# A change to a kernel

A Trainium2 kernel in raw Bass. Each change is traced through the code before it is run; then its result is given, and at the end why.

## The inputs

From the reference program:

~~~python
kernel_name = 'mk_gnn_preln_d1_gnn_r16_14283c'
_drawn_inputs = setup_inputs
def setup_inputs(seed: int=0):
    np.random.seed(seed)
    _w = jnp.asarray
    def _rec_inputs():
        import jax
        import jax.numpy as jnp
        _gk = jax.random.key(seed)
        x = -0.000202 + 1 * jax.random.normal(jax.random.fold_in(_gk, 1), (6250, 128), jnp.float32)
        src = jax.random.randint(jax.random.fold_in(_gk, 2), (200000,), 0, 6250, jnp.int32)
        dst = jnp.minimum((6250 * jax.random.uniform(jax.random.fold_in(_gk, 3), (200000,)) ** 2.0).astype(jnp.int32), 99999)
        _o = jnp.argsort(dst, stable=True)
        src = src[_o]
        dst = dst[_o]
        return (x, src, dst)
    x, src, dst = _rec_inputs()
    def _L0_gnn_setup():
        import jax, jax.numpy as jnp
        import numpy as np
        N = 3125
        E = 50000
        DIN = 128
        H = 256
        DOUT = 128
        NEG_SLOPE = 0.01
        def _lin(key, din, dout):
            return jax.random.normal(key, (din, dout), jnp.float32) * (1.0 / np.sqrt(din))
        def _sage_conv(x, src, dst, Wl, bl, Wr):
            agg = jax.ops.segment_max(x[src], dst, num_segments=x.shape[0])
            agg = jnp.where(jnp.isfinite(agg), agg, 0.0)
            return agg @ Wl + bl + x @ Wr
        key = jax.random.key(seed)
        ks = jax.random.split(key, 10)
        return {'x': jax.random.normal(ks[0], (N, DIN), jnp.float32), 'edge_index': jax.random.randint(ks[1], (2, E), 0, N, dtype=jnp.int64), 'Wl1': _lin(ks[2], DIN, H), 'bl1': jnp.zeros((H,), jnp.float32), 'Wr1': _lin(ks[3], DIN, H), 'Wl2': _lin(ks[4], H, H), 'bl2': jnp.zeros((H,), jnp.float32), 'Wr2': _lin(ks[5], H, H), 'Wl3': _lin(ks[6], H, DOUT), 'bl3': jnp.zeros((DOUT,), jnp.float32), 'Wr3': _lin(ks[7], H, DOUT)}
    _L0_gnn_all = _L0_gnn_setup()
    _L0_gnn_in = {k: v for k, v in _L0_gnn_all.items() if k in ('Wl1', 'bl1', 'Wr1', 'Wl2', 'bl2', 'Wr2', 'Wl3', 'bl3', 'Wr3')}
    del _L0_gnn_all
    return {'x': x, 'src': src, 'dst': dst, 'L0_gnn_Wl1': _L0_gnn_in['Wl1'], 'L0_gnn_bl1': _L0_gnn_in['bl1'], 'L0_gnn_Wr1': _L0_gnn_in['Wr1'], 'L0_gnn_Wl2': _L0_gnn_in['Wl2'], 'L0_gnn_bl2': _L0_gnn_in['bl2'], 'L0_gnn_Wr2': _L0_gnn_in['Wr2'], 'L0_gnn_Wl3': _L0_gnn_in['Wl3'], 'L0_gnn_bl3': _L0_gnn_in['bl3'], 'L0_gnn_Wr3': _L0_gnn_in['Wr3']}
def setup_inputs(seed=0):
    import zlib
    import numpy as np
    out = dict(_drawn_inputs(seed))
    spreads = {'L0_gnn_bl1': (0.0, 0.27), 'L0_gnn_bl2': (0.0, 0.1), 'L0_gnn_bl3': (0.0, 0.285)}
    factors = {}
    for name, (base, spread) in spreads.items():
        noise = np.random.default_rng([zlib.crc32(name.encode()), seed]).standard_normal(out[name].shape)
        drawn = base * np.exp(spread * noise) if base else spread * noise
        out[name] = jnp.asarray(drawn.astype(out[name].dtype))
    for name, factor in factors.items():
        out[name] = (out[name] * factor).astype(out[name].dtype)
    return out
~~~

## The kernel

This version passes the check below. Parts that the changes do not touch are left out, as marked.

~~~python
from contextlib import ExitStack
import concourse.bass as bass
from concourse import mybir
ALU = mybir.AluOpType
ACT = mybir.ActivationFunctionType
AXIS = mybir.AxisListType
F32 = mybir.dt.float32
BF16 = mybir.dt.bfloat16
I32 = mybir.dt.int32
U32 = mybir.dt.uint32
P = 128
LANE_BITS = 7
BLOCKS = 9
BLOCK_COLS = 6
RING_COLS = BLOCKS * BLOCK_COLS
TAIL_TILES = 10
STORES = 5
BANKS = 3
STEP_PAIRS = RING_COLS // 2
BLOCK_PAIRS = BLOCK_COLS // 2
PRIMED = BANKS
ACT_TILES = 8
DMA = 16
LOWEST = -3.4028234663852886e38
TOP_EXPONENT = 0x7F000000
SLOPE = 0.01
EPS = 1e-5
NO_NODE = 1 << 20
def gnn_program(nc, x, src, dst, weights, out):
    NODES, F_IN = x.shape
    COLS = src.shape[1]
    TILES = NODES // P
    STEPS = -(-COLS // RING_COLS)
    LAST = COLS - (STEPS - 1) * RING_COLS
    TAIL_STEPS = TILES // TAIL_TILES
    PAIRS = TILES // 2
    assert TILES % TAIL_TILES == 0
    assert PAIRS < STEPS
    shapes = [wl.shape for wl, _, _ in weights]
    F_MAX = max(max(s) for s in shapes)
    KC_MAX = F_MAX // P
    LOG_ROWS = P * COLS + 1
    SCANS = COLS + 1
    LAST_PAIRS = -(-LAST // 2)
    LIFTS = (STEPS - 1) * STEP_PAIRS + LAST_PAIRS
    STAGED = STEPS * BLOCKS
    assert STEP_PAIRS % BANKS == 0 and BLOCK_COLS % 2 == 0
    assert TILES % 2 == 0 and PAIRS % STORES == 0 and TILES < LAST
    def width(b, last):
        return max(0, min(BLOCK_COLS, LAST - b * BLOCK_COLS)) if last else BLOCK_COLS
    def used_blocks(last):
        return [b for b in range(BLOCKS) if width(b, last)]
    def pairs_before(b, last):
        return min(b * BLOCK_PAIRS, LAST_PAIRS) if last else b * BLOCK_PAIRS
    LANDED = [DMA * ((STEPS - 1) * BLOCK_COLS + width(b, True)) for b in range(BLOCKS)]
    LOGGED = [DMA * (STEPS - 1 + (width(b, True) > 0)) for b in range(BLOCKS)]
    tables = [nc.dram_tensor(f"features_{l}", (NODES, s[0]), F32).ap() for l, s in enumerate(shapes)]
    widths = sorted({s[0] for s in shapes})
    logs = {w: nc.dram_tensor(f"running_max_log_{w}", (LOG_ROWS, w), F32).ap() for w in widths}
    with ExitStack() as ctx:
        def sb(name, shape, dt=F32):
            return ctx.enter_context(nc.sbuf_tensor(name, shape, dt))
        def ps(name, shape, dt=F32):
            return ctx.enter_context(nc.psum_tensor(name, shape, dt))
        def sem(name):
            return ctx.enter_context(nc.semaphore(name))
        ring = sb("ring", [P, RING_COLS * F_MAX])
# ... lines 68 to 70 left out
        HOT = P + TILES
        HOT_WORDS = RING_COLS * HOT // 2
        assert second >= TILES * F_IN and second + max(TILES * F_IN, HOT_WORDS) <= RING_COLS * F_MAX
        hot = ring[:, second:second + HOT_WORDS].bitcast(BF16).rearrange("p (c h) -> p c h", h=HOT)
        own = sb("own", [P, TILES * F_MAX])
        src_t = sb("src_t", [P, STEPS * RING_COLS], I32)
        dst_t = sb("dst_t", [P, COLS], I32)
        restart = sb("restart", [P, COLS])
        dst_lane = sb("dst_lane", [P, COLS], BF16)
        dst_tile = sb("dst_tile", [P, COLS], BF16)
        index_stage = sb("index_stage", [P, BLOCKS, BLOCK_COLS], I32)
# ... lines 82 to 91 left out
        ident = sb("ident", [P, P])
# ... lines 93 to 112 left out
        ends = sb("ends", [P, TILES])
# ... lines 114 to 120 left out
        carry_scan = sb("carry_scan", [P, KC_MAX, P])
        incoming = sb("incoming", [P, KC_MAX, P])
        patch = sb("patch", [P, F_MAX])
        turn_ps = [ps(f"turn_ps{b}", [P, 512]) for b in range(3)]
        mm_ps = [ps(f"mm_ps{b}", [P, 512]) for b in range(3)]
        hist_ps = turn_ps[2]
        carry_ps = ps("carry_ps", [P, 512])
        back_ps = ps("back_ps", [P, 512])
        scan_ps = [mm_ps[2], carry_ps, back_ps]
        lane_ps = turn_ps[1][:, 0:P]
        x_loaded = [sem(f"x_loaded{s}") for s in range(TAIL_STEPS)]
        edges_loaded, weights_loaded = sem("edges_loaded"), sem("weights_loaded")
# ... lines 133 to 136 left out
        h0_done, h0_stored, empty_stored = sem("h0_done"), sem("h0_stored"), sem("empty_stored")
        join_diag, join_spread = sem("join_diag"), sem("join_spread")
        index_staged, gathers_open = sem("index_staged"), sem("gathers_open")
        landed = [sem(f"landed{b}") for b in range(BLOCKS)]
        scan_done = sem("scan_done")
        logged = [sem(f"logged{b}") for b in range(BLOCKS)]
        lifted = sem("lifted")
        hot_ready, hot_used = sem("hot_ready"), [sem(f"hot_used{b}") for b in range(BLOCKS)]
        count_ready, count_spread, ends_step = sem("count_ready"), sem("count_spread"), sem("ends_step")
        in_loaded = [sem(f"in_loaded{b}") for b in range(2)]
# ... lines 147 to 149 left out
            sem("carry_turned"), sem("join_step"), sem("incoming_ready"), sem("incoming_turned"))
        patch_landed, patched, patch_stored = sem("patch_landed"), sem("patched"), sem("patch_stored")
        ends_open = sem("ends_open")
        end_landed = [sem(f"end_landed{t}") for t in range(TILES)]
        agg_turned, mask_done, guard_open, agg_done = (
            sem("agg_turned"), sem("mask_done"), sem("guard_open"), sem("agg_done"))
        z_ready, sum_done, scaled, leaked, h_done = (
            sem("z_ready"), sem("sum_done"), sem("scaled"), sem("leaked"), sem("h_done"))
        agg_zeroed = sem("agg_zeroed")
        h_stored = [sem(f"h_stored{k}") for k in range(STORES)]
        residual_loaded = sem("residual_loaded")
        BINS = NODES + 1
        SLOTS = BINS + P
        next_row = nc.dram_tensor("sort_next_row", (SLOTS, 1), F32).ap()
        sorted_src = nc.dram_tensor("sorted_src", (P * COLS, 1), I32).ap()
        sorted_dst = nc.dram_tensor("sorted_dst", (P * COLS, 1), I32).ap()
# ... lines 166 to 171 left out
        order_checked, order_summed, unsorted_known = (
            sem("order_checked"), sem("order_summed"), sem("unsorted_known"))
# ... lines 174 to 180 left out
        LAYERS = len(shapes)
        CONSTS = 14
        PREP = 14
        ENDS = 7
        N_WEIGHTS = 3 * LAYERS * DMA
        PER_OUT = PAIRS // STORES * DMA
        def log_block(l, step, b, columns):
            w = shapes[l][0]
            body = logs[w][0:P * COLS, :].rearrange("(p c) f -> p (c f)", p=P)
            return body[:, bass.ds((step * BLOCKS + b) * (BLOCK_COLS * w), columns * w)]
        block = ctx.enter_context(nc.Block())
        @block.gpsimd
        def _(pool):
# ... lines 194 to 247 left out
            for l, (w, _n) in enumerate(shapes):
# ... lines 249 to 253 left out
                def gather(i, first, last):
                    for b in used_blocks(last):
                        pool.wait_ge(index_staged, i * BLOCKS + (STAGED * l + b + 1))
                        if not first:
                            pool.wait_ge(logged[b], i * DMA + LOGGED[b] * l)
                        pool.sem_inc(gathers_open, 1)
                        for u in range(width(b, last)):
                            c = b * BLOCK_COLS + u
                            pool.indirect_dma_start(
                                ring[:, c * w:(c + 1) * w], None, tables[l],
                                bass.IndirectOffsetOnAxis(
                                    ap=index_stage[:, b, u:u + 1].bitcast(U32), axis=0),
                            ).then_inc(landed[b], DMA)
# ... lines 267 to 269 left out
                    gather(i, False, False)
                gather(STEPS - 1, False, True)
                for b in range(BLOCKS):
                    pool.wait_ge(logged[b], LOGGED[b] * (l + 1))
                pool.wait_ge(prep_done, PREP)
                pool.indirect_dma_start(
                    patch[:, 0:w], None, logs[w],
# ... lines 277 to 287 left out
                for t in range(TILES):
                    pool.indirect_dma_start(
                        ring[:, t * w:(t + 1) * w], None, logs[w],
                        bass.IndirectOffsetOnAxis(ap=end_row[:, t:t + 1].bitcast(U32), axis=0),
                    ).then_inc(end_landed[t], DMA)
        @block.vector
        def _(dve):
            dve.memset(ones[:, :], 1.0).then_inc(const_done, 1)
            dve.memset(eps[:, :], EPS).then_inc(const_done, 1)
            dve.memset(zero_tiles[:, :], 0.0).then_inc(const_done, 1)
            if COLS < STEPS * RING_COLS:
# ... lines 299 to 401 left out
                dve.wait_ge(sort_done, 6 * DMA)
            def stage_first_step():
                for b in range(BLOCKS):
                    dve.tensor_copy(index_stage[:, b, :], src_t[:, b * BLOCK_COLS:(b + 1) * BLOCK_COLS]
                                    ).then_inc(index_staged, 1)
            stage_first_step()
            dve.tensor_scalar(restart[:, :].bitcast(I32), dst_t[:, :], P - 1, None,
                              ALU.bitwise_and).then_inc(prep_done, 1)
            dve.wait_ge(prep_done, 1)
            dve.tensor_copy(dst_lane[:, :], restart[:, :].bitcast(I32)).then_inc(prep_done, 1)
# ... lines 412 to 414 left out
            dve.wait_ge(prep_done, 3)
            dve.tensor_copy(dst_tile[:, :], restart[:, :].bitcast(I32)).then_inc(prep_done, 1)
            dve.tensor_copy(cols[:, 0:1], dst_t[:, 0:1]).then_inc(prep_done, 1)
            dve.wait_ge(prep_done, 5)
            dve.tensor_scalar(restart[:, :], dst_t[:, :], cols[:, 0:1], None, ALU.is_equal).then_inc(prep_done, 1)
            dve.tensor_tensor(cols[:, 2:3], dst_t[:, 0:1], prev_last[:, :], ALU.is_equal).then_inc(prep_done, 1)
            dve.wait_ge(prep_done, 7)
# ... lines 422 to 437 left out
            for l, (w, n) in enumerate(shapes):
                kc = w // P
                def slot(c):
                    return scan_ps[c // 2 % BANKS][:, c % 2 * w:(c % 2 + 1) * w]
                def make_hot(i, b, wd):
                    dve.wait_ge(hot_used[b], i + 1)
                    at = bass.ds(i * RING_COLS + b * BLOCK_COLS, wd)
                    cols_b = slice(b * BLOCK_COLS, b * BLOCK_COLS + wd)
                    dve.tensor_tensor(hot[:, cols_b, 0:P],
                                      lane_ps.unsqueeze(1).to_broadcast([P, wd, P]),
                                      dst_lane[:, at].unsqueeze(2).to_broadcast([P, wd, P]),
                                      ALU.is_equal).then_inc(hot_ready, 1)
                    dve.tensor_tensor(hot[:, cols_b, P:HOT],
                                      lane_ps[:, 0:TILES].unsqueeze(1).to_broadcast([P, wd, TILES]),
                                      dst_tile[:, at].unsqueeze(2).to_broadcast([P, wd, TILES]),
                                      ALU.is_equal).then_inc(hot_ready, 1)
                def scan_step(i, last):
                    for b in used_blocks(last):
                        if l == 0:
                            make_hot(i, b, width(b, last))
                        dve.wait_ge(landed[b], i * (DMA * BLOCK_COLS) + (LANDED[b] * l + DMA * width(b, last)))
                        for u in range(width(b, last)):
                            c = b * BLOCK_COLS + u
                            if c % 2 == 0:
                                dve.wait_ge(lifted, i * STEP_PAIRS + (LIFTS * l + c // 2 + 1))
                            dve.wait_ge(scan_done, i * RING_COLS + (SCANS * l + c + 1))
                            dve.scalar_tensor_tensor(
                                out=slot(c), in0=slot(c - 1 if c else RING_COLS - 1),
                                scalar=restart[:, bass.ds(i * RING_COLS + c, 1)],
                                in1=ring[:, c * w:(c + 1) * w], op0=ALU.add, op1=ALU.max).then_inc(scan_done, 1)
                dve.wait_ge(const_done, CONSTS)
                if l == 0:
                    dve.wait_ge(h0_stored, DMA * TAIL_STEPS)
                else:
                    dve.wait_ge(lifted, LIFTS * l + PRIMED)
                dve.memset(slot(RING_COLS - 1), 0.0).then_inc(scan_done, 1)
                with dve.Fori(0, STEPS - 1) as i:
                    scan_step(i, False)
                scan_step(STEPS - 1, True)
                if l == 0:
                    dve.wait_ge(count_ready, 1)
                    dve.tensor_copy(count[:, :], hist_ps[:, 0:TILES]).then_inc(ends_step, 1)
# ... lines 480 to 510 left out
                def mask(q):
                    b = q % 3
                    dve.wait_ge(agg_turned, PAIRS * l + q + 1)
                    dve.tensor_scalar(finite[b][:, 0:2 * w], turn_ps[b][:, 0:2 * w].bitcast(I32),
                                      TOP_EXPONENT, TOP_EXPONENT, ALU.bitwise_and, ALU.bitwise_xor
                                      ).then_inc(mask_done, 1)
# ... lines 517 to 523 left out
                def add_own(q):
                    b = q % 3
                    dve.wait_ge(z_ready, PAIRS * l + q + 1)
                    dve.tensor_tensor(z_sum[b][:, 0:2 * n], mm_ps[b][:, 0:2 * n],
                                      own[:, q * 2 * n:(q + 1) * 2 * n], ALU.add).then_inc(sum_done, 1)
# ... lines 529 to 562 left out
        def _(pe):
            for b in range(BLOCKS):
                pe.sem_inc(hot_used[b], 1)
            pe.wait_ge(order_checked, 3)
            pe.matmul(back_ps[:, 0:1], ones[:, :], cols[:, 5:6], start=True, stop=True).then_inc(order_summed, 1)
            pe.wait_ge(join_diag, 2)
            for f in range(2):
                mm = pe.matmul(carry_ps[:, f * P:(f + 1) * P], ones[:, :], diag[:, f, :],
                               start=True, stop=True)
            mm.then_inc(join_spread, 1)
            pe.wait_ge(weights_loaded, N_WEIGHTS)
            for l, (w, n) in enumerate(shapes):
# ... lines 575 to 581 left out
                def own_project(j, p):
                    pe.wait_ge(in_copied, j * 2 + (TILES * l + p + 1))
                    for c in range(kc):
                        pe.matmul(mm_ps[p][:, 0:n], h_turned[p][:, c, :], wr_sb[l][:, c, :],
                                  start=(c == 0), stop=False)
                    pe.matmul(mm_ps[p][:, 0:n], ones[0:1, :], b_sb[l][:, :],
                              start=False, stop=True).then_inc(own_mm, 1)
                def own_pair(j):
                    for p in range(2):
                        own_turn(j, p)
                        own_project(j, p)
                def histogram(i, b, last):
                    pe.wait_ge(hot_ready, i * (2 * BLOCKS) + 2 * (b + 1))
                    for u in range(width(b, last)):
                        c = b * BLOCK_COLS + u
                        mm = pe.matmul(hist_ps[:, 0:TILES], hot[:, c, 0:P], hot[:, c, P:HOT],
                                       start=False, stop=False, skip_group_check=True)
                    mm.then_inc(hot_used[b], 1)
# ... lines 600 to 622 left out
                else:
                    with pe.Fori(0, PAIRS) as i:
                        own_pair(i)
                pe.wait_ge(lifted, LIFTS * (l + 1) + PRIMED)
                for c in range(kc):
                    turn = pe.transpose(carry_ps[:, c * P:(c + 1) * P],
                                        ring[:, (LAST - 1) * w + c * P:(LAST - 1) * w + (c + 1) * P], ident[:, :])
# ... lines 630 to 634 left out
                def turn_pair(q):
                    b = q % 3
                    if q >= 3:
                        pe.wait_ge(agg_done, PAIRS * l + q - 2)
                    for t in range(2):
                        k = 2 * q + t
                        pe.wait_ge(end_landed[k], DMA * (l + 1))
                        for c in range(kc):
                            turn = pe.transpose(turn_ps[b][:, t * w + c * P:t * w + (c + 1) * P],
                                                ring[:, k * w + c * P:k * w + (c + 1) * P], ident[:, :])
                    turn.then_inc(agg_turned, 1)
# ... lines 646 to 665 left out
        def _(act):
            def deviation(s):
                t = slice(s * TAIL_TILES, (s + 1) * TAIL_TILES)
                act.wait_ge(var_done, TAIL_TILES * (s + 1))
                nc.scalar.activation(std[:, t], mean_var[:, t, 1], ACT.Sqrt, bias=eps[:, 0:1]).then_inc(std_done, 1)
            act.sem_inc(lifted, PRIMED)
            act.wait_ge(const_done, CONSTS)
            deviation(0)
            for s in range(TAIL_STEPS):
# ... lines 675 to 682 left out
            for l, (w, n) in enumerate(shapes):
# ... lines 684 to 688 left out
                if l == LAYERS - 1:
                    act.dma_start(own[:, TILES * n:TILES * (n + F_IN)].rearrange("p (t f) -> p t f", f=F_IN),
                                  x.rearrange("(t p) f -> p t f", p=P)).then_inc(residual_loaded, DMA)
                def load(tile, p):
                    act.dma_start(h_in[p][:, 0:w], tables[l][bass.ds(tile * P, P), :]).then_inc(in_loaded[p], DMA)
                def lift(i, b, last):
                    for j in range(pairs_before(b, last), pairs_before(b + 1, last)):
                        c, wd = 2 * j, min(2, LAST - 2 * j) if last else 2
                        act.wait_ge(scan_done, i * RING_COLS + (SCANS * l + 1 + min(c + wd + 1, LAST if last else 1 << 20)))
                        nc.scalar.activation(ring[:, c * w:(c + wd) * w], scan_ps[j % BANKS][:, 0:wd * w],
                                             ACT.Copy).then_inc(lifted, 1)
                def stage(i, b, last):
                    if last:
                        if l < LAYERS - 1:
                            nc.scalar.activation(index_stage[:, b, :],
                                                 src_t[:, b * BLOCK_COLS:(b + 1) * BLOCK_COLS],
                                                 ACT.Copy).then_inc(index_staged, 1)
                    else:
                        nc.scalar.activation(
                            index_stage[:, b, :],
                            src_t[:, bass.ds(i * RING_COLS + (RING_COLS + b * BLOCK_COLS), BLOCK_COLS)],
                            ACT.Copy).then_inc(index_staged, 1)
                def keep_turned(j, p, more):
                    act.wait_ge(in_turned, j * 2 + (TILES * l + p + 1))
                    nc.scalar.activation(h_turned[p][:, :, :].rearrange("p c m -> p (c m)")[:, 0:w],
                                         turn_ps[0][:, 0:w], ACT.Copy).then_inc(in_copied, 1)
                    if more:
                        load(j * 2 + (p + 2), p)
                def keep_own(j, p):
                    act.wait_ge(own_mm, j * 2 + (TILES * l + p + 1))
                    act.wait_ge(weights_loaded, N_WEIGHTS)
                    nc.scalar.activation(own[:, bass.ds(j * (2 * n) + p * n, n)], mm_ps[p][:, 0:n],
                                         ACT.Copy).then_inc(own_done, 1)
                def lift_step(i, last, own_tiles, more):
                    for b in used_blocks(last):
                        lift(i, b, last)
                        stage(i, b, last)
                        if own_tiles and b in (0, 4):
                            keep_turned(i, b // 4, more)
                        elif own_tiles and b in (2, 6):
                            keep_own(i, b // 4)
                load(0, 0)
                load(1, 1)
                with act.Fori(0, PAIRS - 1) as i:
                    lift_step(i, False, True, True)
                lift_step(PAIRS - 1, False, True, False)
                if STEPS - 1 > PAIRS:
                    with act.Fori(PAIRS, STEPS - 1) as i:
                        lift_step(i, False, False, False)
                lift_step(STEPS - 1, True, False, False)
                for q in range(PAIRS):
                    b = q % 3
                    act.wait_ge(z_ready, PAIRS * l + q + 1)
# ... lines 742 to 744 left out
                                         scale=SLOPE).then_inc(scaled, 1)
        @block.sync
        def _(sp):
            x_rows = x.rearrange("(t p) f -> p t f", p=P)
            h0_rows = tables[0].rearrange("(t p) f -> p t f", p=P)
            for s in range(TAIL_STEPS):
                t = slice(s * TAIL_TILES, (s + 1) * TAIL_TILES)
                sp.dma_start(x_all[:, t, :], x_rows[:, t, :]).then_inc(x_loaded[s], DMA)
                if s == 0:
                    sp.dma_start(dst_t[:, :], dst).then_inc(edges_loaded, DMA)
                    with nc.allow_non_contiguous_dma(reason="one word of each partition's run of edges"):
                        sp.dma_start(prev_last[1:P, :], dst[0:P - 1, COLS - 1:COLS]).then_inc(edges_loaded, DMA)
            sp.dma_start(src_t[:, 0:COLS], src).then_inc(edges_loaded, DMA)
            for l, (wl, bl, wr) in enumerate(weights):
                sp.dma_start(wr_sb[l][:, :, :], wr.rearrange("(c p) n -> p c n", p=P)).then_inc(weights_loaded, DMA)
                sp.dma_start(wl_sb[l][:, :, :], wl.rearrange("(c p) n -> p c n", p=P)).then_inc(weights_loaded, DMA)
                sp.dma_start(b_sb[l][:, :], bl.rearrange("(a n) -> a n", a=1)).then_inc(weights_loaded, DMA)
            sp.wait_ge(const_done, CONSTS)
            for w in widths:
                sp.dma_start(logs[w][P * COLS:LOG_ROWS, :], empty_row[:, 0:w]).then_inc(empty_stored, DMA)
            for s in range(TAIL_STEPS):
                t = slice(s * TAIL_TILES, (s + 1) * TAIL_TILES)
                sp.wait_ge(h0_done, ACT_TILES * (s + 1))
                sp.wait_ge(h0_rest_done, s + 1)
                sp.dma_start(h0_rows[:, t, :], h0_all[:, t, :]).then_inc(h0_stored, DMA)
            for l, (w, n) in enumerate(shapes):
                def log_step(i, last):
                    for b in used_blocks(last):
                        c, columns = b * BLOCK_COLS, width(b, last)
                        sp.wait_ge(lifted, i * STEP_PAIRS + (LIFTS * l + PRIMED + pairs_before(b + 1, last)))
                        sp.dma_start(log_block(l, i, b, columns), ring[:, c * w:(c + columns) * w]
                                     ).then_inc(logged[b], DMA)
                with sp.Fori(0, STEPS - 1) as i:
                    log_step(i, False)
                log_step(STEPS - 1, True)
                made = tables[l + 1] if l < LAYERS - 1 else out
                for q in range(PAIRS):
                    sp.wait_ge(h_done, PAIRS * l + q + 1)
                    rows = made[q * 2 * P:(q + 1) * 2 * P, :]
                    sp.dma_start(rows.rearrange("(t p) f -> p t f", p=P),
                                 h_out[q % STORES][:, 0:2 * n].rearrange("p (t f) -> p t f", f=n)
                                 ).then_inc(h_stored[q % STORES], DMA)
            for b in range(STORES):
                sp.wait_ge(h_stored[b], PER_OUT * LAYERS)
def kernel(**inputs):
    import numpy as np
    import concourse.bacc as bacc
    from concourse.bass_utils import run_bass_kernel_spmd
    x = np.ascontiguousarray(inputs["x"])
    nodes, features = x.shape
    edges = inputs["src"].shape[0]
    group = P * TAIL_TILES
    rows = -(-nodes // group) * group
    cols = -(-edges // P)
    def filled(a, size, fill):
        whole = np.full(size, fill, a.dtype)
        whole[:a.shape[0]] = a
        return whole.reshape(P, -1)
    x_rows = np.zeros((rows, features), x.dtype)
    x_rows[:nodes] = x
    arrays = {
        "x": x_rows,
        "src": filled(np.asarray(inputs["src"]), P * cols, 0),
        "dst": filled(np.asarray(inputs["dst"]), P * cols, NO_NODE),
    }
    layers = [f"L0_gnn_{part}{l}" for l in (1, 2, 3) for part in ("Wl", "bl", "Wr")]
    for name in layers:
        arrays[name] = np.ascontiguousarray(inputs[name])
    nc = bacc.Bacc("TRN2", target_bir_lowering=False, num_devices=1)
    given = {
        name: nc.dram_tensor(name, a.shape, mybir.dt.from_np(a.dtype), kind="ExternalInput").ap()
        for name, a in arrays.items()
    }
    out = nc.dram_tensor("out", (rows, arrays["L0_gnn_Wl3"].shape[1]), F32, kind="ExternalOutput").ap()
    weights = [tuple(given[name] for name in layers[3 * l:3 * l + 3]) for l in range(3)]
    gnn_program(nc, given["x"], given["src"], given["dst"], weights, out)
    r = run_bass_kernel_spmd(nc, [arrays], core_ids=[0])
    return r.results[0]["out"][:nodes]
~~~

## The check

Each version is built for the chip and then run in the instruction-level simulator with its race detector on. The run must end, and the outputs must be finite and agree with the reference within bounds. A version can fail by a data race, a semaphore race, a deadlock, NaN or inf, wrong values, a read of memory that it has not written, or a refusal by the build. The simulator fills memory that was never written with NaN and refuses most reads of bytes that still belong to an earlier tile.

## Change 1, to the kernel above

~~~diff
--- before.py
+++ after.py
@@ -10,15 +10,16 @@
 U32 = mybir.dt.uint32
 P = 128
 LANE_BITS = 7
-BLOCKS = 9
+BLOCKS = 10
 BLOCK_COLS = 6
-RING_COLS = BLOCKS * BLOCK_COLS
+ROW_COLS = 2
+POOL_COLS = BLOCKS * BLOCK_COLS
+RING_COLS = POOL_COLS + ROW_COLS
+ROWS_AT = (BLOCKS - 1) * BLOCK_COLS
+ROW_REGS = 16
 TAIL_TILES = 10
 STORES = 5
-BANKS = 3
-STEP_PAIRS = RING_COLS // 2
-BLOCK_PAIRS = BLOCK_COLS // 2
-PRIMED = BANKS
+PRIMED = BLOCK_COLS + ROW_COLS
 ACT_TILES = 8
 DMA = 16
 LOWEST = -3.4028234663852886e38
@@ -35,25 +36,25 @@
     TAIL_STEPS = TILES // TAIL_TILES
     PAIRS = TILES // 2
     assert TILES % TAIL_TILES == 0
-    assert PAIRS < STEPS
+    assert PAIRS == STEPS - 1 and P // ROW_REGS < BLOCKS
     shapes = [wl.shape for wl, _, _ in weights]
     F_MAX = max(max(s) for s in shapes)
     KC_MAX = F_MAX // P
     LOG_ROWS = P * COLS + 1
     SCANS = COLS + 1
-    LAST_PAIRS = -(-LAST // 2)
-    LIFTS = (STEPS - 1) * STEP_PAIRS + LAST_PAIRS
     STAGED = STEPS * BLOCKS
-    assert STEP_PAIRS % BANKS == 0 and BLOCK_COLS % 2 == 0
-    assert TILES % 2 == 0 and PAIRS % STORES == 0 and TILES < LAST
+    assert TILES % 2 == 0 and PAIRS % STORES == 0 and LAST <= ROWS_AT
     def width(b, last):
         return max(0, min(BLOCK_COLS, LAST - b * BLOCK_COLS)) if last else BLOCK_COLS
+    def first_col(b):
+        return b * BLOCK_COLS + (ROW_COLS if b == BLOCKS - 1 else 0)
+    def logged_cols(b, last):
+        return (ROWS_AT, BLOCK_COLS + ROW_COLS) if b == BLOCKS - 1 else (b * BLOCK_COLS, width(b, last))
     def used_blocks(last):
         return [b for b in range(BLOCKS) if width(b, last)]
-    def pairs_before(b, last):
-        return min(b * BLOCK_PAIRS, LAST_PAIRS) if last else b * BLOCK_PAIRS
     LANDED = [DMA * ((STEPS - 1) * BLOCK_COLS + width(b, True)) for b in range(BLOCKS)]
     LOGGED = [DMA * (STEPS - 1 + (width(b, True) > 0)) for b in range(BLOCKS)]
+    LOGGED_FROM = [DMA * (b == BLOCKS - 1) for b in range(BLOCKS)]
     tables = [nc.dram_tensor(f"features_{l}", (NODES, s[0]), F32).ap() for l, s in enumerate(shapes)]
     widths = sorted({s[0] for s in shapes})
     logs = {w: nc.dram_tensor(f"running_max_log_{w}", (LOG_ROWS, w), F32).ap() for w in widths}
@@ -121,12 +122,15 @@
         carry_scan = sb("carry_scan", [P, KC_MAX, P])
         incoming = sb("incoming", [P, KC_MAX, P])
         patch = sb("patch", [P, F_MAX])
+        row_in = [sb(f"row_in{e}", [P, F_MAX]) for e in range(ROW_COLS)]
+        row_cols = sb("row_cols", [P, STEPS * ROW_COLS])
+        row_list = sb("row_list", [STEPS * ROW_COLS, P], I32)
+        row_next = [sb(f"row_next{e}", [1, P], I32) for e in range(ROW_COLS)]
         turn_ps = [ps(f"turn_ps{b}", [P, 512]) for b in range(3)]
         mm_ps = [ps(f"mm_ps{b}", [P, 512]) for b in range(3)]
         hist_ps = turn_ps[2]
         carry_ps = ps("carry_ps", [P, 512])
         back_ps = ps("back_ps", [P, 512])
-        scan_ps = [mm_ps[2], carry_ps, back_ps]
         lane_ps = turn_ps[1][:, 0:P]
         x_loaded = [sem(f"x_loaded{s}") for s in range(TAIL_STEPS)]
         edges_loaded, weights_loaded = sem("edges_loaded"), sem("weights_loaded")
@@ -140,7 +144,11 @@
         landed = [sem(f"landed{b}") for b in range(BLOCKS)]
         scan_done = sem("scan_done")
         logged = [sem(f"logged{b}") for b in range(BLOCKS)]
-        lifted = sem("lifted")
+        row_cols_ready, rows_turned, row_list_made = sem("row_cols_ready"), sem("rows_turned"), sem("row_list_made")
+        row_list_stored = sem("row_list_stored")
+        row_list_loaded = [sem(f"row_list_loaded{e}") for e in range(ROW_COLS)]
+        rows_open = sem("rows_open")
+        rows_landed = [[sem(f"rows_landed{l}_{e}") for e in range(ROW_COLS)] for l in range(len(shapes))]
         hot_ready, hot_used = sem("hot_ready"), [sem(f"hot_used{b}") for b in range(BLOCKS)]
         count_ready, count_spread, ends_step = sem("count_ready"), sem("count_spread"), sem("ends_step")
         in_loaded = [sem(f"in_loaded{b}") for b in range(2)]
@@ -150,7 +158,7 @@
             sem("carry_turned"), sem("join_step"), sem("incoming_ready"), sem("incoming_turned"))
         patch_landed, patched, patch_stored = sem("patch_landed"), sem("patched"), sem("patch_stored")
         ends_open = sem("ends_open")
-        end_landed = [sem(f"end_landed{t}") for t in range(TILES)]
+        end_landed = [sem(f"end_landed{q}") for q in range(PAIRS)]
         agg_turned, mask_done, guard_open, agg_done = (
             sem("agg_turned"), sem("mask_done"), sem("guard_open"), sem("agg_done"))
         z_ready, sum_done, scaled, leaked, h_done = (
@@ -158,6 +166,7 @@
         agg_zeroed = sem("agg_zeroed")
         h_stored = [sem(f"h_stored{k}") for k in range(STORES)]
         residual_loaded = sem("residual_loaded")
+        row_lists = nc.dram_tensor("row_lists", (STEPS * ROW_COLS, P), I32).ap()
         BINS = NODES + 1
         SLOTS = BINS + P
         next_row = nc.dram_tensor("sort_next_row", (SLOTS, 1), F32).ap()
@@ -184,10 +193,23 @@
         ENDS = 7
         N_WEIGHTS = 3 * LAYERS * DMA
         PER_OUT = PAIRS // STORES * DMA
-        def log_block(l, step, b, columns):
+        def log_block(l, step, c, columns):
             w = shapes[l][0]
             body = logs[w][0:P * COLS, :].rearrange("(p c) f -> p (c f)", p=P)
-            return body[:, bass.ds((step * BLOCKS + b) * (BLOCK_COLS * w), columns * w)]
+            return body[:, bass.ds(step * (RING_COLS * w) + c * w, columns * w)]
+        ROW_LISTS = STEPS
+        FULL_ROWS = P * DMA
+        def list_step(engine, e, step, l):
+            engine.dma_start(row_next[e][:, :], row_lists[bass.ds(step * ROW_COLS + e, 1), :]
+                             ).then_inc(row_list_loaded[e], DMA)
+        def fetch_rows(engine, regs, e, g, l):
+            w = shapes[l][0]
+            engine.load(regs, row_next[e][0:1, g * ROW_REGS:(g + 1) * ROW_REGS])
+            for k in range(ROW_REGS):
+                p = g * ROW_REGS + k
+                node = engine.snap(regs[k], min_val=0, max_val=NODES - 1)
+                engine.dma_start(row_in[e][p:p + 1, 0:w], tables[l][bass.ds(node, 1), :]
+                                 ).then_inc(rows_landed[l][e], DMA)
         block = ctx.enter_context(nc.Block())
         @block.gpsimd
         def _(pool):
@@ -255,10 +277,12 @@
                     for b in used_blocks(last):
                         pool.wait_ge(index_staged, i * BLOCKS + (STAGED * l + b + 1))
                         if not first:
-                            pool.wait_ge(logged[b], i * DMA + LOGGED[b] * l)
+                            pool.wait_ge(logged[b], i * DMA + (LOGGED[b] * l + LOGGED_FROM[b]))
+                        if b == BLOCKS - 1:
+                            pool.wait_ge(logged[0], i * DMA + (LOGGED[0] * l + DMA))
                         pool.sem_inc(gathers_open, 1)
                         for u in range(width(b, last)):
-                            c = b * BLOCK_COLS + u
+                            c = first_col(b) + u
                             pool.indirect_dma_start(
                                 ring[:, c * w:(c + 1) * w], None, tables[l],
                                 bass.IndirectOffsetOnAxis(
@@ -270,7 +294,7 @@
                     gather(i, False, False)
                 gather(STEPS - 1, False, True)
                 for b in range(BLOCKS):
-                    pool.wait_ge(logged[b], LOGGED[b] * (l + 1))
+                    pool.wait_ge(logged[b], LOGGED[b] * (l + 1) + LOGGED_FROM[b])
                 pool.wait_ge(prep_done, PREP)
                 pool.indirect_dma_start(
                     patch[:, 0:w], None, logs[w],
@@ -289,9 +313,10 @@
                     pool.indirect_dma_start(
                         ring[:, t * w:(t + 1) * w], None, logs[w],
                         bass.IndirectOffsetOnAxis(ap=end_row[:, t:t + 1].bitcast(U32), axis=0),
-                    ).then_inc(end_landed[t], DMA)
+                    ).then_inc(end_landed[t // 2], DMA)
         @block.vector
         def _(dve):
+            dve.sem_inc(scan_done, PRIMED)
             dve.memset(ones[:, :], 1.0).then_inc(const_done, 1)
             dve.memset(eps[:, :], EPS).then_inc(const_done, 1)
             dve.memset(zero_tiles[:, :], 0.0).then_inc(const_done, 1)
@@ -402,9 +427,12 @@
                 dve.wait_ge(sort_done, 6 * DMA)
             def stage_first_step():
                 for b in range(BLOCKS):
-                    dve.tensor_copy(index_stage[:, b, :], src_t[:, b * BLOCK_COLS:(b + 1) * BLOCK_COLS]
+                    dve.tensor_copy(index_stage[:, b, :], src_t[:, first_col(b):first_col(b) + BLOCK_COLS]
                                     ).then_inc(index_staged, 1)
             stage_first_step()
+            dve.tensor_copy(row_cols[:, :].rearrange("p (s e) -> p s e", e=ROW_COLS),
+                            src_t[:, :].rearrange("p (s c) -> p s c", c=RING_COLS)[:, :, ROWS_AT:ROWS_AT + ROW_COLS]
+                            ).then_inc(row_cols_ready, 1)
             dve.tensor_scalar(restart[:, :].bitcast(I32), dst_t[:, :], P - 1, None,
                               ALU.bitwise_and).then_inc(prep_done, 1)
             dve.wait_ge(prep_done, 1)
@@ -415,6 +443,8 @@
             dve.wait_ge(prep_done, 3)
             dve.tensor_copy(dst_tile[:, :], restart[:, :].bitcast(I32)).then_inc(prep_done, 1)
             dve.tensor_copy(cols[:, 0:1], dst_t[:, 0:1]).then_inc(prep_done, 1)
+            dve.wait_ge(rows_turned, 1)
+            dve.tensor_copy(row_list[:, :], back_ps[0:STEPS * ROW_COLS, 0:P]).then_inc(row_list_made, 1)
             dve.wait_ge(prep_done, 5)
             dve.tensor_scalar(restart[:, :], dst_t[:, :], cols[:, 0:1], None, ALU.is_equal).then_inc(prep_done, 1)
             dve.tensor_tensor(cols[:, 2:3], dst_t[:, 0:1], prev_last[:, :], ALU.is_equal).then_inc(prep_done, 1)
@@ -438,11 +468,12 @@
             for l, (w, n) in enumerate(shapes):
                 kc = w // P
                 def slot(c):
-                    return scan_ps[c // 2 % BANKS][:, c % 2 * w:(c % 2 + 1) * w]
-                def make_hot(i, b, wd):
+                    return ring[:, c * w:(c + 1) * w]
+                def make_hot(i, b, last):
+                    c, wd = logged_cols(b, last)
                     dve.wait_ge(hot_used[b], i + 1)
-                    at = bass.ds(i * RING_COLS + b * BLOCK_COLS, wd)
-                    cols_b = slice(b * BLOCK_COLS, b * BLOCK_COLS + wd)
+                    at = bass.ds(i * RING_COLS + c, wd)
+                    cols_b = slice(c, c + wd)
                     dve.tensor_tensor(hot[:, cols_b, 0:P],
                                       lane_ps.unsqueeze(1).to_broadcast([P, wd, P]),
                                       dst_lane[:, at].unsqueeze(2).to_broadcast([P, wd, P]),
@@ -451,29 +482,42 @@
                                       lane_ps[:, 0:TILES].unsqueeze(1).to_broadcast([P, wd, TILES]),
                                       dst_tile[:, at].unsqueeze(2).to_broadcast([P, wd, TILES]),
                                       ALU.is_equal).then_inc(hot_ready, 1)
-                def scan_step(i, last):
+                def scan(i, c, rows):
+                    dve.wait_ge(scan_done, i * RING_COLS + (SCANS * l + PRIMED + c + 1))
+                    dve.scalar_tensor_tensor(
+                        out=slot(c), in0=slot(c - 1 if c else RING_COLS - 1),
+                        scalar=restart[:, bass.ds(i * RING_COLS + c, 1)],
+                        in1=rows, op0=ALU.add, op1=ALU.max).then_inc(scan_done, 1)
+                def stage(i, b):
+                    dve.tensor_copy(index_stage[:, b, :],
+                                    src_t[:, bass.ds(i * RING_COLS + (RING_COLS + first_col(b)), BLOCK_COLS)]
+                                    ).then_inc(index_staged, 1)
+                def scan_step(i, last, more):
                     for b in used_blocks(last):
                         if l == 0:
-                            make_hot(i, b, width(b, last))
+                            make_hot(i, b, last)
+                        if b == BLOCKS - 1:
+                            dve.wait_ge(logged[b], i * DMA + (LOGGED[b] * l + LOGGED_FROM[b]))
+                            for e in range(ROW_COLS):
+                                dve.wait_ge(rows_landed[l][e], i * FULL_ROWS + FULL_ROWS)
+                                scan(i, ROWS_AT + e, row_in[e][:, 0:w])
                         dve.wait_ge(landed[b], i * (DMA * BLOCK_COLS) + (LANDED[b] * l + DMA * width(b, last)))
+                        if more:
+                            stage(i, b)
                         for u in range(width(b, last)):
-                            c = b * BLOCK_COLS + u
-                            if c % 2 == 0:
-                                dve.wait_ge(lifted, i * STEP_PAIRS + (LIFTS * l + c // 2 + 1))
-                            dve.wait_ge(scan_done, i * RING_COLS + (SCANS * l + c + 1))
-                            dve.scalar_tensor_tensor(
-                                out=slot(c), in0=slot(c - 1 if c else RING_COLS - 1),
-                                scalar=restart[:, bass.ds(i * RING_COLS + c, 1)],
-                                in1=ring[:, c * w:(c + 1) * w], op0=ALU.add, op1=ALU.max).then_inc(scan_done, 1)
+                            scan(i, first_col(b) + u, slot(first_col(b) + u))
+                    if last and l < LAYERS - 1:
+                        for b in range(BLOCKS):
+                            dve.tensor_copy(index_stage[:, b, :],
+                                            src_t[:, first_col(b):first_col(b) + BLOCK_COLS]
+                                            ).then_inc(index_staged, 1)
                 dve.wait_ge(const_done, CONSTS)
                 if l == 0:
                     dve.wait_ge(h0_stored, DMA * TAIL_STEPS)
-                else:
-                    dve.wait_ge(lifted, LIFTS * l + PRIMED)
                 dve.memset(slot(RING_COLS - 1), 0.0).then_inc(scan_done, 1)
                 with dve.Fori(0, STEPS - 1) as i:
-                    scan_step(i, False)
-                scan_step(STEPS - 1, True)
+                    scan_step(i, False, True)
+                scan_step(STEPS - 1, True, False)
                 if l == 0:
                     dve.wait_ge(count_ready, 1)
                     dve.tensor_copy(count[:, :], hist_ps[:, 0:TILES]).then_inc(ends_step, 1)
@@ -563,8 +607,12 @@
         def _(pe):
             for b in range(BLOCKS):
                 pe.sem_inc(hot_used[b], 1)
+            pe.sem_inc(logged[BLOCKS - 1], LOGGED_FROM[BLOCKS - 1])
             pe.wait_ge(order_checked, 3)
             pe.matmul(back_ps[:, 0:1], ones[:, :], cols[:, 5:6], start=True, stop=True).then_inc(order_summed, 1)
+            pe.wait_ge(row_cols_ready, 1)
+            pe.wait_ge(unsorted_known, 1)
+            pe.transpose(back_ps[0:STEPS * ROW_COLS, 0:P], row_cols[:, :], ident[:, :]).then_inc(rows_turned, 1)
             pe.wait_ge(join_diag, 2)
             for f in range(2):
                 mm = pe.matmul(carry_ps[:, f * P:(f + 1) * P], ones[:, :], diag[:, f, :],
@@ -592,8 +640,8 @@
                         own_project(j, p)
                 def histogram(i, b, last):
                     pe.wait_ge(hot_ready, i * (2 * BLOCKS) + 2 * (b + 1))
-                    for u in range(width(b, last)):
-                        c = b * BLOCK_COLS + u
+                    first, columns = logged_cols(b, last)
+                    for c in range(first, first + columns):
                         mm = pe.matmul(hist_ps[:, 0:TILES], hot[:, c, 0:P], hot[:, c, P:HOT],
                                        start=False, stop=False, skip_group_check=True)
                     mm.then_inc(hot_used[b], 1)
@@ -623,7 +671,7 @@
                 else:
                     with pe.Fori(0, PAIRS) as i:
                         own_pair(i)
-                pe.wait_ge(lifted, LIFTS * (l + 1) + PRIMED)
+                pe.wait_ge(scan_done, SCANS * (l + 1) + PRIMED)
                 for c in range(kc):
                     turn = pe.transpose(carry_ps[:, c * P:(c + 1) * P],
                                         ring[:, (LAST - 1) * w + c * P:(LAST - 1) * w + (c + 1) * P], ident[:, :])
@@ -636,9 +684,9 @@
                     b = q % 3
                     if q >= 3:
                         pe.wait_ge(agg_done, PAIRS * l + q - 2)
+                    pe.wait_ge(end_landed[q], 2 * DMA * (l + 1))
                     for t in range(2):
                         k = 2 * q + t
-                        pe.wait_ge(end_landed[k], DMA * (l + 1))
                         for c in range(kc):
                             turn = pe.transpose(turn_ps[b][:, t * w + c * P:t * w + (c + 1) * P],
                                                 ring[:, k * w + c * P:k * w + (c + 1) * P], ident[:, :])
@@ -668,7 +716,7 @@
                 t = slice(s * TAIL_TILES, (s + 1) * TAIL_TILES)
                 act.wait_ge(var_done, TAIL_TILES * (s + 1))
                 nc.scalar.activation(std[:, t], mean_var[:, t, 1], ACT.Sqrt, bias=eps[:, 0:1]).then_inc(std_done, 1)
-            act.sem_inc(lifted, PRIMED)
+            regs = [act.alloc_register(f"act_row{k}") for k in range(ROW_REGS)]
             act.wait_ge(const_done, CONSTS)
             deviation(0)
             for s in range(TAIL_STEPS):
@@ -691,23 +739,6 @@
                                   x.rearrange("(t p) f -> p t f", p=P)).then_inc(residual_loaded, DMA)
                 def load(tile, p):
                     act.dma_start(h_in[p][:, 0:w], tables[l][bass.ds(tile * P, P), :]).then_inc(in_loaded[p], DMA)
-                def lift(i, b, last):
-                    for j in range(pairs_before(b, last), pairs_before(b + 1, last)):
-                        c, wd = 2 * j, min(2, LAST - 2 * j) if last else 2
-                        act.wait_ge(scan_done, i * RING_COLS + (SCANS * l + 1 + min(c + wd + 1, LAST if last else 1 << 20)))
-                        nc.scalar.activation(ring[:, c * w:(c + wd) * w], scan_ps[j % BANKS][:, 0:wd * w],
-                                             ACT.Copy).then_inc(lifted, 1)
-                def stage(i, b, last):
-                    if last:
-                        if l < LAYERS - 1:
-                            nc.scalar.activation(index_stage[:, b, :],
-                                                 src_t[:, b * BLOCK_COLS:(b + 1) * BLOCK_COLS],
-                                                 ACT.Copy).then_inc(index_staged, 1)
-                    else:
-                        nc.scalar.activation(
-                            index_stage[:, b, :],
-                            src_t[:, bass.ds(i * RING_COLS + (RING_COLS + b * BLOCK_COLS), BLOCK_COLS)],
-                            ACT.Copy).then_inc(index_staged, 1)
                 def keep_turned(j, p, more):
                     act.wait_ge(in_turned, j * 2 + (TILES * l + p + 1))
                     nc.scalar.activation(h_turned[p][:, :, :].rearrange("p c m -> p (c m)")[:, 0:w],
@@ -719,23 +750,27 @@
                     act.wait_ge(weights_loaded, N_WEIGHTS)
                     nc.scalar.activation(own[:, bass.ds(j * (2 * n) + p * n, n)], mm_ps[p][:, 0:n],
                                          ACT.Copy).then_inc(own_done, 1)
-                def lift_step(i, last, own_tiles, more):
-                    for b in used_blocks(last):
-                        lift(i, b, last)
-                        stage(i, b, last)
-                        if own_tiles and b in (0, 4):
-                            keep_turned(i, b // 4, more)
-                        elif own_tiles and b in (2, 6):
-                            keep_own(i, b // 4)
+                def rows_step(i, more):
+                    act.wait_ge(scan_done, i * RING_COLS + (SCANS * l + PRIMED + 1 - BLOCK_COLS))
+                    act.wait_ge(row_list_loaded[1], i * DMA + DMA * (ROW_LISTS * l + 1))
+                    act.sem_inc(rows_open, 1)
+                    for g in range(P // ROW_REGS):
+                        fetch_rows(act, regs, 1, g, l)
+                        if g in (1, 5):
+                            keep_turned(i, g // 4, more)
+                        elif g in (3, 7):
+                            keep_own(i, g // 4)
+                    list_step(act, 1, i + 1, l)
+                if l == 0:
+                    act.wait_ge(row_list_stored, DMA)
+                else:
+                    act.wait_ge(row_list_loaded[1], DMA * ROW_LISTS * l)
+                list_step(act, 1, 0, l)
                 load(0, 0)
                 load(1, 1)
-                with act.Fori(0, PAIRS - 1) as i:
-                    lift_step(i, False, True, True)
-                lift_step(PAIRS - 1, False, True, False)
-                if STEPS - 1 > PAIRS:
-                    with act.Fori(PAIRS, STEPS - 1) as i:
-                        lift_step(i, False, False, False)
-                lift_step(STEPS - 1, True, False, False)
+                with act.Fori(0, STEPS - 2) as i:
+                    rows_step(i, True)
+                rows_step(STEPS - 2, False)
                 for q in range(PAIRS):
                     b = q % 3
                     act.wait_ge(z_ready, PAIRS * l + q + 1)
@@ -745,6 +780,7 @@
                                          scale=SLOPE).then_inc(scaled, 1)
         @block.sync
         def _(sp):
+            regs = [sp.alloc_register(f"sp_row{k}") for k in range(ROW_REGS)]
             x_rows = x.rearrange("(t p) f -> p t f", p=P)
             h0_rows = tables[0].rearrange("(t p) f -> p t f", p=P)
             for s in range(TAIL_STEPS):
@@ -768,15 +804,35 @@
                 sp.wait_ge(h0_rest_done, s + 1)
                 sp.dma_start(h0_rows[:, t, :], h0_all[:, t, :]).then_inc(h0_stored, DMA)
             for l, (w, n) in enumerate(shapes):
-                def log_step(i, last):
-                    for b in used_blocks(last):
-                        c, columns = b * BLOCK_COLS, width(b, last)
-                        sp.wait_ge(lifted, i * STEP_PAIRS + (LIFTS * l + PRIMED + pairs_before(b + 1, last)))
-                        sp.dma_start(log_block(l, i, b, columns), ring[:, c * w:(c + columns) * w]
-                                     ).then_inc(logged[b], DMA)
+                def log(i, b, last):
+                    c, columns = logged_cols(b, last)
+                    read_by = c + columns + (b < (used_blocks(True)[-1] if last else BLOCKS - 1))
+                    sp.wait_ge(scan_done, i * RING_COLS + (SCANS * l + PRIMED + 1 + read_by))
+                    sp.dma_start(log_block(l, i, c, columns), ring[:, c * w:(c + columns) * w]
+                                 ).then_inc(logged[b], DMA)
+                def rows_step(i):
+                    sp.wait_ge(row_list_loaded[0], i * DMA + DMA * (ROW_LISTS * l + 1))
+                    sp.sem_inc(rows_open, 1)
+                    for b in range(BLOCKS):
+                        if b < P // ROW_REGS:
+                            fetch_rows(sp, regs, 0, b, l)
+                        if b == P // ROW_REGS - 1:
+                            list_step(sp, 0, i + 1, l)
+                        log(i, b, False)
+                if l == 0:
+                    sp.wait_ge(row_list_made, 1)
+                    sp.dma_start(row_lists, row_list[:, :]).then_inc(row_list_stored, DMA)
+                    sp.wait_ge(row_list_stored, DMA)
+                    sp.wait_ge(h0_stored, DMA * TAIL_STEPS)
+                else:
+                    sp.wait_ge(row_list_loaded[0], DMA * ROW_LISTS * l)
+                    for b in range(STORES):
+                        sp.wait_ge(h_stored[b], PER_OUT * l)
+                list_step(sp, 0, 0, l)
                 with sp.Fori(0, STEPS - 1) as i:
-                    log_step(i, False)
-                log_step(STEPS - 1, True)
+                    rows_step(i)
+                for b in used_blocks(True):
+                    log(STEPS - 1, b, True)
                 made = tables[l + 1] if l < LAYERS - 1 else out
                 for q in range(PAIRS):
                     sp.wait_ge(h_done, PAIRS * l + q + 1)
~~~

### Trace

**Step 1. The hunks in order.**
- Constants: BLOCKS 10, ROW_COLS 2, RING_COLS 62, ROWS_AT 54, PRIMED 8; BANKS and the pair constants go.
- Asserts: `PAIRS == STEPS - 1`, `LAST <= ROWS_AT`; `TILES < LAST` goes. `first_col`, `logged_cols` and LOGGED_FROM are new.
- Buffers: `row_in`, `row_cols`, `row_list`, `row_next` added; `scan_ps` removed.
- Semaphores: `lifted` removed; row semaphores added; `end_landed` is now one per pair.
- DRAM `row_lists`; helpers `list_step`, `fetch_rows`.
- Pool: block 9 gathers columns 56..61, with an extra wait on `logged[0]`.
- Vector: primes `scan_done`, builds row lists, scans in place in `ring`, stages indices.
- PE: transposes `row_cols` into `back_ps`; waits `scan_done` where it waited `lifted`.
- Act: lift and stage removed; fetches rows for e=1. SP: fetches rows for e=0, logs on `scan_done`.

**Step 2. Shapes.** NODES is 6400, TILES 50, PAIRS 25, COLS 1563. STEPS is ceil(1563/62) = 26 and LAST is 13, so PAIRS = 25 = STEPS-1, 128/16 = 8 < 10 and 13 <= 54. The last widths are 6, 6, 1. SCANS = 1564 = 1 + 25·62 + 13. `hot` needs 62·178/2 = 5518 words; `second` is left out, but its assert guards the fit. The ring grows 8192 bytes and the row buffers about 4 KB; the whole SBUF total cannot be formed. Semaphores fall in number: 25 fewer `end_landed` and one `lifted`, against about 16 added.

**Step 3. Row list.** `row_cols` covers 26·62 = 1612 columns of `src_t`; the pad past 1563 is behind `if COLS < STEPS * RING_COLS`, whose body is left out. The fp32 transpose of [128,52] gives [52,128], values below 6400 are exact, and output dtype equals input. Does it overwrite `back_ps[:, 0:1]` before Vector reads the order sum? `pe.wait_ge(unsorted_known, 1)` and `row_cols_ready`, which Vector raises after the sort decision, stand in front. `ident` is now read earlier; its writer and Vector's earlier `const_done` waits are left out. SP stores the list after `row_list_made` and both queues wait `row_list_stored` before reading it.

**Step 4. List loads.** Each layer issues list 0, then i+1 for i = 0..24: 26 loads, equal to ROW_LISTS. The wait at trip i is 16·(i + 26l + 1), and only one load is in flight. Row 2·25+1 = 51 is inside 52. The overwrite of `row_next[e]` is issued after group 7's register load on the same engine. Each register becomes a value through `snap`. Closed.

**Step 5. Reuse of row_in.** For e=1, Act waits 62i + 1564l + 3. The scan of column c in step i-1 leaves 9 + 1564l + 62(i-1) + c + 1, so equality is c = 55, exactly the scan that reads `row_in[1]`. Trip 0 of layer 0 passes on the primed 8; trip 0 of layer 1 needs 1567 of 1572, past every row scan. For e=0, SP reaches trip i after `log(i-1, 9)`, whose wait covers column 61. A full step adds 128·16 = 2048 to `rows_landed`, 51200 a layer, and no later step's increments can enter because the next fetches follow the scans. Vector waits for the full count, as the Trainium skill's DMA page requires.

**Step 6. In-place scan against gathers and logs.** `read_by` adds one scan beyond each block but the last of a step, so block 0 logs after column 6 is scanned, and column 5 has been read as `in0`. Block 8 waits for column 54. Block 9's last column, 61, is read by column 0 of the next step; may the gather overwrite it? `pool.wait_ge(logged[0], ...+ DMA)` of that same step follows column 6. On the first trip this also protects the memset of slot 61. Columns 54 and 55 are written by Vector after `logged[9]` reaches 16i+16 (+400l), with PE's 16 as the initial credit; SP cannot supply the first 16 before that wait. The last block logs 13 columns exactly.

**Step 7. Could they wait in a cycle?** Blocks 0..8 of Vector need no rows, and `make_hot(i, 9)` precedes the row waits, so PE's histograms of step i do not need rows. SP fetches all eight groups by b=7, before `log(i, 8)`, the first log needing column 54. Of the logs of step i, Pool's block 9 waits only for log 0. Act's `keep_turned` and `keep_own` need PE, which needs `hot` and loads already issued; `i` reaches 24 = PAIRS-1 with `more` False. The PE loop around the histogram is left out; what it does when STEPS-1 equals PAIRS is not shown.

**Step 8. Staging.** Ten first copies plus 25·10 make STAGED = 260. Each restage follows the full `landed[b]`, so the gather has read its indices. The next layer's copies come after blocks 0..2 landed in step 25 and 3..9 in step 24. The largest index is 24·62+62+56+6 = 1612. Closed.

**Step 9. Carry column.** `ring` column 12 is now under the end gathers. Can `t = 12` overwrite it before PE's transpose? The gathers read logs that must hold the patch, and the patch follows the carry; the wait itself lies in the left-out lines around `ends_open`. The pair semaphore waits 32(l+1), both full gathers.

**Step 10. Waits lost with `lifted`.** PE's old wait on all lifts also followed every `keep_own`, since Act lifted the last step after them. Now `scan_done` covers Act's trip 24 only through `rows_landed[l][1]`, and group 7 is fetched before `keep_own(24, 1)`. Does anything order that copy before `project_pair` rewrites `mm_ps[1]` and `add_own` reads `own`? The printed `own_project` relies on `in_copied`, and `add_own` waits only `z_ready`. `own_done` is incremented for this purpose, but any wait on it is in left-out lines (`project_pair` and neighbours). It remains possible, not shown.

**Step 11. Operands.** `scalar_tensor_tensor` takes SBUF operands starting at partition 0; for the gathered columns the output equals `in1`, an exact in-place pattern. Row fetches are plain copies on SP and Act, hardware-generated as the Trainium skill allows. Log offsets step·62w + c·w match the partition's edge order.

**Step 12. Forecast.** No printed line gives a fault. The main risk is the `keep_own` order of step 10, a possible race, then unseen space and the early `ident` read. The riskiest new access is the in-place overwrite of slot 61 by the block 9 gather, closed by `pool.wait_ge(logged[0], i * DMA + (LOGGED[0] * l + DMA))`. The version is expected to pass.

Verdict before the run: it passes the check (chance of passing: 70 in 100).

### Result

The version failed with a semaphore race.

~~~text
SemaphoreRace: The program ends on core 0 but no engine of the core is ordered after these semaphore increments. Wait for each on core 0 before the program ends (a plain Pool drain also waits for Pool's own DMAs):
  semaphore $148 row_list_loaded0: SP (I-15612) (incremented it to 1248)
  semaphore $149 row_list_loaded1: Activation (I-12346) (incremented it to 1248)
~~~

## Trying a fix

The message says that no engine is ordered after the increments that take `row_list_loaded0` (issued by SP) and `row_list_loaded1` (issued by Activation) to 1248. Change 1's `list_step` calls load lists 0 to 25 in each of three layers: 16·26·3 = 1248. The wait in `rows_step` asks for 16·(i + 26l + 1), at most 16·77 = 1232, in trip 24 of the last layer. That trip then issues `list_step` for list 25, the 78th load. Layers 1 and 2 start with a wait for the preceding layer's whole count; after the last layer nothing does. The repair can wait for 1248 on both semaphores. SP's closing waits can hold both; skipping the unused load instead would need a peeled SP trip and new counts.

~~~diff
--- before.py
+++ after.py
@@ -843,4 +843,6 @@
             for b in range(STORES):
                 sp.wait_ge(h_stored[b], PER_OUT * LAYERS)
+            for e in range(ROW_COLS):
+                sp.wait_ge(row_list_loaded[e], DMA * ROW_LISTS * LAYERS)
 def kernel(**inputs):
     import numpy as np
~~~

The added waits ask for 16·26·3 = 1248 on each semaphore, exactly the total issued, so SP ends after both last loads. They cannot deadlock: SP's own load is issued before its final stores, and Activation's load needs nothing from SP's end. No space or count changes. The message names only these two semaphores; the remaining risk is a fault it hid; the `keep_own` order rests on left-out lines. Chance of passing: 88 in 100.

The patched version passed the check.

The run confirms that the two closing waits for 1248 on `row_list_loaded` remove the reported fault; the patch cures it for the check, and the version was not run on a chip. It gives up nothing of the change beyond SP ending after both loads. The order of `keep_own` rests, as the forecast says, on left-out lines. Act's own end could hold the wait for `row_list_loaded[1]` instead.

## Why change 1 failed

The deciding rule comes from the message: each DMA's semaphore increment, like these two, must be ordered before the end of some engine of the core. Before the change these loads did not exist, and SP's closing waits on `h_stored` covered its last stores. By the code, the last loads bring rows 50 and 51 of `row_lists` into `row_next`, which nothing reads afterwards, so no output can change.

On a chip. Only the checker objects to this; by the code and the pages no harm to the result on a chip follows (not run).

The trace in hindsight. Step 4 went wrong. It counted "26 loads, equal to ROW_LISTS", wrote the trip wait as 16·(i + 26l + 1), and ended "Closed" after checking the row bound and the reuse of `row_next`. It did not put the last trip of the last layer into its own formula. The `else` branches with `DMA * ROW_LISTS * l` run only for l = 1 and 2, and the printed end of the SP block waits on `h_stored` only, so the gap was visible before the run.

Step 12's statement that no printed line gives a fault falls with it. Two smaller slips decide nothing: in step 6 it is the last step, not the last block, that logs 13 columns (6, 6 and 1), and in step 8 the number 1612 is the exclusive end of the slice, so the largest column read is 1611.

The possible race of step 10, `keep_own(24, 1)` against later use of `mm_ps[1]` and `own`, was left open. The patched version keeps those lines unchanged and the check reports nothing there; that settles nothing about a chip. The counts c = 55 in step 5 and 2048 per step hold on recounting.

To carry over. When a loop prefetches one trip ahead by DMA, put the last trip of the last layer into the wait formula and compare it with the total issued. For the check, some engine of the core must be ordered after the surplus load's increment before the program ends, even if its data is never read: here by a wait for the count, as the message asks; by the message, for Pool's own DMAs a plain Pool drain also serves.
